# Attention, routed experts and a quantised feed-forward layer with reordered weights

A Trainium2 kernel in Tile, and a series of changes to it. Each change is traced through the code, then its result is given.

`attention_phase` projects each of four batches, runs causal attention over 16 heads with a stabilised softmax, routes tokens, and between batches reorders and rounds one feed-forward weight to e4m3 values, stored with its scales in DRAM tiles. `expert_phase` runs the shared and the eight expert networks on all tokens and adds the shared results and the experts' weighted results into `y`; `ffn_phase` then loads the rounded weights and applies the last layer. TensorE does the products into PSUM banks, VectorE and ScalarE evacuate them, GpSimd issues the indirect gathers, and the SP queue carries the plain DMAs. Buffers come from tile pools whose tags rotate through `bufs` slots. Tile derives semaphore waits from the recorded reads and writes of each tile, the DRAM tiles included.

## The inputs

The reference program's inputs, by name, type and shape:

~~~text
x: float32 [4, 512, 512]
cond_1: float32 [4, 1]
itok_B_0_6: int32 [4]
L0_cond_Wq: float32 [512, 512]
L0_cond_Wk: float32 [512, 512]
L0_cond_Wv: float32 [512, 512]
L0_cond_Wo: float32 [512, 512]
L0_ffn_gate_weight: float32 [64, 512]
L0_ffn_inv_mapping: int32 [8, 8]
L0_ffn_mask_up_W: float32 [8, 512, 8]
L0_ffn_gate_W: float32 [8, 352, 512]
L0_ffn_gate_qa: float32 [8, 8, 8, 512]
L0_ffn_gate_qb: float32 [8, 8, 352, 8]
L0_ffn_gate_scale: float32 [8, 352]
L0_ffn_up_W: float32 [8, 352, 512]
L0_ffn_up_qa: float32 [8, 8, 8, 512]
L0_ffn_up_qb: float32 [8, 8, 352, 8]
L0_ffn_up_scale: float32 [8, 352]
L0_ffn_down_W: float32 [8, 512, 352]
L0_ffn_down_qa: float32 [8, 8, 8, 352]
L0_ffn_down_qb: float32 [8, 8, 512, 8]
L0_ffn_down_scale: float32 [8, 512]
L0_ffn_sh_gate_W: float32 [704, 512]
L0_ffn_sh_up_W: float32 [704, 512]
L0_ffn_sh_down_W: float32 [512, 704]
L1_cond_W: float32 [512, 512]
L1_cond_A: float32 [8, 16, 512]
L1_cond_Bm: float32 [8, 512, 16]
L1_cond_scalings: float32 [8]
L1_ffn_w_gate: float32 [1408, 512]
L1_ffn_w_up: float32 [1408, 512]
L1_ffn_w_down: float32 [512, 1408]
L1_ffn_up_reorder_index: int32 [512]
L1_ffn_down_reorder_index: int32 [1408]
~~~

## The kernel

This version passes the check below.

~~~python
from contextlib import ExitStack
import concourse.bass as bass
import concourse.tile as tile
from concourse import bass_isa, mybir
from concourse.masks import make_identity
from concourse._compat import with_exitstack
F32 = mybir.dt.float32
BF = mybir.dt.bfloat16
I32 = mybir.dt.int32
AF = mybir.ActivationFunctionType
ALU = mybir.AluOpType
AX = mybir.AxisListType
PSUM = bass.MemoryType.PSUM
DRAM = bass.MemoryType.DRAM
P = 128
B, S, D = 4, 512, 512
T = B * S
NT = T // P
ND = D // P
NH, HD = 16, 32
E, F, K = 64, 8, 8
KR = 64
I0 = 352
TOPK = 6
I1 = 1408
NI = I1 // P
ITILES = [(0, 128), (128, 128), (256, 96)]
NCHUNK = [(0, 512), (512, 512), (1024, 384)]
BIG = 3.0e38
FP8_MAX = 448.0
EXP_BITS = 0x7F800000
ROUND = 1.5 * 2.0**20
LEAST_NORMAL = 2.0**-6
def round_e4m3(nc, out, v, tmp):
    nc.vector.tensor_scalar(
        tmp.bitcast(I32), v.bitcast(I32), EXP_BITS, None, ALU.bitwise_and
    )
    nc.vector.tensor_scalar(tmp, tmp, LEAST_NORMAL, ROUND, ALU.max, ALU.mult)
    nc.gpsimd.tensor_tensor(v, v, tmp, ALU.add)
    nc.vector.tensor_tensor(out, v, tmp, ALU.subtract)
@with_exitstack
def tile_kernel(ctx: ExitStack, tc: tile.TileContext, a: dict, out: bass.AP):
    nc = tc.nc
    V, A, G, PE = nc.vector, nc.scalar, nc.gpsimd, nc.tensor
    def transpose(o, i):
        if i.dtype == F32 and i.shape[-1] < P:
            PE.matmul(o, i, ident, start=True, stop=True)
        else:
            PE.transpose(o, i, ident if i.dtype == F32 else identb)
    dram = ctx.enter_context(tc.tile_pool(name="dram", bufs=1, space=DRAM))
    const = ctx.enter_context(tc.tile_pool(name="const", bufs=1))
    ident = const.tile([P, P], F32, name="ident")
    make_identity(nc, ident)
    identb = const.tile([P, P], BF, name="identb")
    V.tensor_copy(identb, ident)
    qg_d = dram.tile([D, I1], BF, name="qg_d")
    qu_d = dram.tile([D, I1], BF, name="qu_d")
    qd_d = dram.tile([I1, D], BF, name="qd_d")
    sg_d = dram.tile([1, I1], F32, name="sg_d")
    su_d = dram.tile([1, I1], F32, name="su_d")
    sd_d = dram.tile([1, D], F32, name="sd_d")
    hs_ctx = ExitStack()
    hpool = hs_ctx.enter_context(tc.tile_pool(name="hpool", bufs=1))
    hsT = hpool.tile([P, ND, T], F32, name="hsT")
    soft = hpool.tile([P, NT, E], F32, name="soft")
    share = hpool.tile([P, NT, F], F32, name="share")
    attention_phase(tc, a, hsT, soft, share, transpose,
                    dict(g=(qg_d, sg_d), u=(qu_d, su_d), d=(qd_d, sd_d)), dram)
    ypool = ctx.enter_context(tc.tile_pool(name="ypool", bufs=1, side="right"))
    y = ypool.tile([P, NT, D], F32, name="y")
    nc.sync.dma_start(y, a["x"].rearrange("(n p) d -> p n d", p=P))
    expert_phase(tc, a, hsT, soft, share, y, transpose)
    hs_ctx.close()
    ffn_phase(tc, a, y, out, transpose,
              dict(g=(qg_d, sg_d), u=(qu_d, su_d), d=(qd_d, sd_d)))
def attention_phase(tc, a, hsT, soft, share, transpose, quant, dram):
    nc = tc.nc
    V, A, G, PE = nc.vector, nc.scalar, nc.gpsimd, nc.tensor
    with ExitStack() as ctx:
        wp = ctx.enter_context(tc.tile_pool(name="aw", bufs=1))
        ap = ctx.enter_context(tc.tile_pool(name="aa", bufs=1))
        sp = ctx.enter_context(tc.tile_pool(name="as", bufs=3))
        pp = ctx.enter_context(tc.tile_pool(name="prep", bufs=1))
        ps_s = ctx.enter_context(tc.tile_pool(name="ps_s", bufs=3, space=PSUM))
        ps_t = ctx.enter_context(tc.tile_pool(name="ps_t", bufs=2, space=PSUM))
        ps_o = ctx.enter_context(tc.tile_pool(name="ps_o", bufs=1, space=PSUM))
        ps_m = ctx.enter_context(tc.tile_pool(name="ps_m", bufs=2, space=PSUM))
        def load_x(b):
            xT = ap.tile([P, ND, S], F32, tag="xT", name=f"xT_{b}", bufs=2)
            nc.sync.dma_start(
                xT, a["xT"][:, b * S : (b + 1) * S].rearrange("(c p) t -> p c t", p=P)
            )
            return xT
        w = {}
        xT = load_x(0)
        for n in ("Wq", "Wk", "Wv", "Wo"):
            w[n] = wp.tile([P, ND, D], F32, name=n)
            nc.sync.dma_start(w[n], a[n].rearrange("(c p) e -> p c e", p=P))
        wr = wp.tile([P, ND, E], F32, name="wr")
        nc.sync.dma_start(wr, a["gate_w"].rearrange("(c p) e -> p c e", p=P))
        nbeta = wp.tile([P, B], F32, name="nbeta")
        nc.sync.dma_start(nbeta, a["cond"].partition_broadcast(P))
        V.tensor_scalar(nbeta, nbeta, 4.0, -(HD**-0.5), ALU.min, ALU.mult)
        mask = wp.tile([P, S], F32, name="mask")
        G.memset(mask, 0.0)
        G.affine_select(
            out=mask, in_=mask, pattern=[[-1, S]], compare_op=ALU.is_ge, fill=BIG,
            base=S - P, channel_multiplier=1,
        )
        iota_i = wp.tile([P, 1], I32, name="iota_i")
        G.iota(iota_i, pattern=[[0, 1]], base=0, channel_multiplier=1)
        iota_f = wp.tile([P, 1], F32, name="iota_f")
        V.tensor_copy(iota_f, iota_i)
        inv_i = wp.tile([E, E], I32, name="inv_i")
        nc.sync.dma_start(inv_i, a["inv"].partition_broadcast(E))
        pick = wp.tile([E, E], F32, name="pick")
        V.tensor_copy(pick, inv_i)
        V.tensor_scalar(pick, pick, iota_f[:E], None, ALU.is_equal)
        up = wp.tile([P, ND], I32, name="up")
        nc.sync.dma_start(up, a["up_idx"])
        down = wp.tile([P, NI], I32, name="down")
        nc.sync.dma_start(down, a["down_idx"])
        down2 = wp.tile([P, NI], I32, name="down2")
        def gather(o, src, idx):
            G.indirect_dma_start(
                out=o, out_offset=None, in_=src,
                in_offset=bass.IndirectOffsetOnAxis(ap=idx, axis=0),
            )
        for c in range(NI):
            gather(down2[:, c : c + 1], a["down_row"], down[:, c : c + 1])
        def quantise_weight(name, stage, n_tiles, width):
            q_d, s_d = quant[name]
            am = pp.tile([P, width], F32, tag="am", name=f"am_{name}")
            V.tensor_reduce(
                am, stage.rearrange("p j n -> p n j"), AX.X, ALU.max,
                apply_absolute_value=True,
            )
            mx = pp.tile([P, width], F32, tag="mx", name=f"mx_{name}")
            G.partition_all_reduce(mx, am, P, bass_isa.ReduceOp.absmax)
            V.reciprocal(am, mx)
            V.tensor_scalar_mul(am, am, FP8_MAX)
            sc = pp.tile([1, width], F32, tag="sc", name=f"sc_{name}")
            V.tensor_scalar_mul(sc, mx[0:1], 1.0 / FP8_MAX)
            nc.sync.dma_start(s_d, sc)
            for j in range(n_tiles):
                V.tensor_tensor(stage[:, j], stage[:, j], am, ALU.mult)
                tmp = pp.tile([P, width], F32, tag="mx", name=f"tmp_{name}_{j}")
                q = pp.tile([P, width], BF, tag="q", name=f"q_{name}_{j}", bufs=2)
                round_e4m3(nc, q, stage[:, j], tmp)
                nc.sync.dma_start(q_d[j * P : (j + 1) * P, :], q)
        def prepare_up(name, src):
            scr = dram.tile([D, I1], F32, name=f"scr_{name}")
            for c in range(NI):
                wn = pp.tile([P, D], F32, tag="wn", name=f"wn_{name}_{c}", bufs=2)
                gather(wn, src, down2[:, c : c + 1])
                pt = ps_m.tile([P, ND, P], F32, tag="mm", name=f"wp_{name}_{c}")
                for h in range(ND):
                    transpose(pt[:, h], wn[:, h * P : (h + 1) * P])
                wt = pp.tile([P, ND, P], F32, tag="wt", name=f"wt_{name}_{c}", bufs=2)
                A.copy(wt, pt)
                nc.sync.dma_start(
                    scr[:, c * P : (c + 1) * P].rearrange("(h p) n -> p h n", p=P), wt
                )
            stage = pp.tile([P, ND, I1], F32, tag="stage", name=f"stage_{name}")
            for j in range(ND):
                gather(stage[:, j], scr, up[:, j : j + 1])
            quantise_weight(name, stage, ND, I1)
        def prepare_down():
            stage = pp.tile([P, NI, D], F32, tag="stage", name="stage_d")
            for c in range(NI):
                gather(stage[:, c], a["w_downT"], down[:, c : c + 1])
            quantise_weight("d", stage, NI, D)
        prepare = [
            lambda: prepare_up("g", a["w_gate"]),
            lambda: prepare_up("u", a["w_up"]),
            prepare_down,
        ]
        def project(b, xT):
            qT = ap.tile([P, ND, S], F32, tag="qT", name=f"qT_{b}")
            kT = ap.tile([P, ND, S], F32, tag="kT", name=f"kT_{b}")
            v = ap.tile([P, ND, D], F32, tag="v", name=f"v_{b}")
            for e in range(ND):
                cols = slice(e * P, (e + 1) * P)
                for n, dst in (("Wq", qT), ("Wk", kT), ("Wv", v)):
                    ps = ps_m.tile([P, S], F32, tag="mm", name=f"{n}_{b}_{e}")
                    for d in range(ND):
                        lhsT, rhs = w[n][:, d, cols], xT[:, d]
                        if n == "Wv":
                            lhsT, rhs = xT[:, d, cols], w[n][:, d]
                        PE.matmul(ps, lhsT, rhs, start=d == 0, stop=d == ND - 1)
                    if n == "Wq":
                        V.tensor_scalar_mul(dst[:, e], ps, nbeta[:, b : b + 1])
                    elif n == "Wk":
                        A.copy(dst[:, e], ps)
                    else:
                        V.tensor_copy(dst[:, e], ps)
            return qT, kT, v
        def attend(b, qT, kT, v):
            oT = ap.tile([P, ND, S], F32, tag="oT", name=f"oT_{b}")
            for i in range(ND):
                n = (i + 1) * P
                rows = slice(i * P, (i + 1) * P)
                least = sp.tile([P, NH], F32, tag="least", name=f"least_{b}_{i}")
                total = sp.tile([P, NH], F32, tag="total", name=f"total_{b}_{i}")
                po = ps_o.tile([P, NH, HD], F32, tag="o", name=f"po_{b}_{i}")
                def scores(h):
                    at, c = slice(32 * (h % 4), 32 * (h % 4) + 32), h // 4
                    ps = ps_s.tile([P, S], F32, tag="s", name=f"ps_{b}_{i}_{h}")
                    PE.matmul(ps[:, :n], qT[at, c, rows], kT[at, c, :n], start=True, stop=True)
                    s = sp.tile([P, S], F32, tag="s", name=f"s_{b}_{i}_{h}")
                    V.tensor_tensor_reduce(
                        out=s[:, :n], in0=ps[:, :n], in1=mask[:, S - n :], scale=1.0,
                        scalar=3.4e38, op0=ALU.add, op1=ALU.min,
                        accum_out=least[:, h : h + 1],
                    )
                    p = sp.tile([P, S], F32, tag="p", name=f"p_{b}_{i}_{h}")
                    A.activation(
                        p[:, :n], s[:, :n], AF.Exp, bias=least[:, h : h + 1], scale=-1.0,
                        accum_out=total[:, h : h + 1],
                    )
                    return p
                def values(h, p):
                    pt = ps_t.tile([P, ND, P], F32, tag="t", name=f"pt_{b}_{i}_{h}")
                    for kb in range(i + 1):
                        transpose(pt[:, kb], p[:, kb * P : (kb + 1) * P])
                    pT = sp.tile([P, ND, P], F32, tag="pT", name=f"pT_{b}_{i}_{h}")
                    V.tensor_copy(pT[:, : i + 1], pt[:, : i + 1])
                    for kb in range(i + 1):
                        PE.matmul(
                            po[:, h], pT[:, kb], v[:, kb, h * HD : (h + 1) * HD],
                            start=kb == 0, stop=kb == i,
                        )
                ahead = [scores(0), scores(1)]
                for h in range(NH):
                    if h + 2 < NH:
                        ahead.append(scores(h + 2))
                    values(h, ahead[h])
                V.reciprocal(total, total)
                o = sp.tile([P, NH, HD], F32, tag="o", name=f"o_{b}_{i}", bufs=2)
                V.tensor_tensor(
                    o, po, total.unsqueeze(2).to_broadcast([P, NH, HD]), ALU.mult
                )
                o = o.rearrange("p h d -> p (h d)")
                pt = ps_t.tile([P, ND, P], F32, tag="t", name=f"ot_{b}_{i}")
                for c in range(ND):
                    transpose(pt[:, c], o[:, c * P : (c + 1) * P])
                A.copy(oT[:, :, rows], pt)
            for e in range(ND):
                ps = ps_m.tile([P, S], F32, tag="mm", name=f"hs_{b}_{e}")
                for c in range(ND):
                    PE.matmul(
                        ps, w["Wo"][:, c, e * P : (e + 1) * P], oT[:, c],
                        start=c == 0, stop=c == ND - 1,
                    )
                A.copy(hsT[:, e, b * S : (b + 1) * S], ps)
        def softmax(o, src, groups, width, name):
            m = sp.tile([P, groups], F32, tag="sm_m", name=f"m_{name}", bufs=1)
            V.tensor_reduce(m, src, AX.X, ALU.max)
            V.tensor_tensor(
                o, src, m.unsqueeze(2).to_broadcast([P, groups, width]), ALU.subtract
            )
            A.activation(o, o, AF.Exp)
            V.tensor_reduce(m, o, AX.X, ALU.add)
            V.reciprocal(m, m)
            V.tensor_tensor(o, o, m.unsqueeze(2).to_broadcast([P, groups, width]), ALU.mult)
        def route(b):
            n = S // P
            lg = ps_m.tile([P, n, E], F32, tag="mm", name=f"lg_{b}")
            for t in range(n):
                for d in range(ND):
                    PE.matmul(
                        lg[:, t], hsT[:, d, b * S + t * P : b * S + (t + 1) * P], wr[:, d],
                        start=d == 0, stop=d == ND - 1,
                    )
            prob = sp.tile([P, n, E + 2], F32, tag="prob", name=f"prob_{b}", bufs=1)
            V.memset(prob[:, :, E:], -1.0)
            lgs = sp.tile([P, n, E], F32, tag="lgs", name=f"lgs_{b}", bufs=1)
            V.tensor_copy(lgs, lg)
            softmax(prob[:, :, :E], lgs, n, E, f"r{b}")
            top = sp.tile([P, n, 8], F32, tag="top", name=f"top_{b}", bufs=1)
            left = sp.tile([P, n, E + 2], F32, tag="left", name=f"left_{b}", bufs=1)
            for t in range(n):
                V.max(top[:, t], prob[:, t, :E])
            V.memset(top[:, :, TOPK:], -1.0)
            for t in range(n):
                V.match_replace(left[:, t], top[:, t], prob[:, t], -2.0)
            dense = sp.tile([P, n, E], F32, tag="dense", name=f"dense_{b}", bufs=1)
            V.scalar_tensor_tensor(
                dense, left[:, :, :E], 0.0, prob[:, :, :E], ALU.is_lt, ALU.mult
            )
            pt = ps_m.tile([E, n, P], F32, tag="mm", name=f"dt_{b}")
            for t in range(n):
                transpose(pt[:, t], dense[:, t])
            dT = sp.tile([E, n, P], F32, tag="dT", name=f"dT_{b}", bufs=1)
            V.tensor_copy(dT, pt)
            pf = ps_m.tile([P, n, E], F32, tag="mm", name=f"pf_{b}")
            for t in range(n):
                PE.matmul(pf[:, t], dT[:, t], pick, start=True, stop=True)
            flat = sp.tile([P, n * F, K], F32, tag="flat", name=f"flat_{b}", bufs=1)
            V.tensor_copy(flat, pf.rearrange("p t (f k) -> p (t f) k", k=K))
            rows = slice(b * n, (b + 1) * n)
            V.tensor_reduce(
                share[:, rows].rearrange("p t f -> p (t f)"), flat, AX.X, ALU.add
            )
            far = sp.tile([P, n * F, K], F32, tag="lgs", name=f"far_{b}", bufs=1)
            V.tensor_scalar(far, flat, 0.0, -1.0e9, ALU.is_equal, ALU.mult)
            V.tensor_tensor(flat, flat, far, ALU.add)
            softmax(
                soft[:, rows].rearrange("p t (f k) -> p (t f) k", k=K), flat, n * F, K, f"s{b}"
            )
        heads = project(0, xT)
        for b in range(B):
            nxt = load_x(b + 1) if b + 1 < B else None
            attend(b, *heads)
            if b < len(prepare):
                prepare[b]()
            if nxt is not None:
                heads = project(b + 1, nxt)
            route(b)
def expert_phase(tc, a, hsT, soft, share, y, transpose):
    nc = tc.nc
    V, A, G, PE = nc.vector, nc.scalar, nc.gpsimd, nc.tensor
    with ExitStack() as ctx:
        cp = ctx.enter_context(tc.tile_pool(name="ec", bufs=1))
        wp = ctx.enter_context(tc.tile_pool(name="ew", bufs=2))
        sp = ctx.enter_context(tc.tile_pool(name="es", bufs=2))
        ps_g = ctx.enter_context(tc.tile_pool(name="ps_g", bufs=2, space=PSUM))
        ps_m = ctx.enter_context(tc.tile_pool(name="ps_m2", bufs=2, space=PSUM))
        ps_y = ctx.enter_context(tc.tile_pool(name="ps_y", bufs=2, space=PSUM))
        spread = cp.tile([K, 2, K, 8], F32, name="spread")
        G.memset(spread, 0.0)
        G.affine_select(
            out=spread, in_=spread, pattern=[[0, 2], [1, K], [0, 8]],
            compare_op=ALU.not_equal, fill=1.0, base=0, channel_multiplier=-1,
        )
        spread = spread.rearrange("k g j r -> k (g j r)")
        def load(shape, src, tag, name):
            t = wp.tile(shape, F32, tag=tag, name=name)
            nc.sync.dma_start(t, src)
            return t
        def load_inner(width, src, tag, name):
            t = wp.tile([P, 3, width], F32, tag=tag, name=name)
            nc.sync.dma_start(t[:, 0:2], src[0 : 2 * P].rearrange("(c p) h -> p c h", p=P))
            nc.sync.dma_start(t[: I0 - 2 * P, 2], src[2 * P : I0])
            return t
        def load_dense(name, g, u, d):
            w = {}
            for n, src in (("g", g), ("u", u)):
                w[n] = load([P, ND, I0], src.rearrange("(c p) i -> p c i", p=P), "w" + n, n + name)
            w["d"] = load_inner(D, d, "wd", "d" + name)
            return w
        def load_expert(f):
            n = f"_{f}"
            w = load_dense(n, a["gWT"][f], a["uWT"][f], a["dWT"][f])
            w["mu"] = load([K, D], a["muT"][f], "mu", "mu" + n)
            w["qa"] = load([P, ND, P], a["qaT"][f].rearrange("(c p) m -> p c m", p=P), "qa", "qa" + n)
            w["dqa"] = load_inner(KR, a["dqaT"][f], "dqa", "dqa" + n)
            qb = load([P, I0], a["qbT"][f], "qb", "qb" + n)
            s = wp.tile([P, I0], F32, tag="gs", name="gs" + n)
            nc.sync.dma_start(s[0:KR], a["gate_s"][f].partition_broadcast(KR))
            nc.sync.dma_start(s[KR:], a["up_s"][f].partition_broadcast(KR))
            G.tensor_tensor(qb, qb, s, ALU.mult)
            w["qb"] = qb
            dqb = load([KR, D], a["dqbT"][f], "dqb", "dqb" + n)
            s = load([KR, D], a["down_s"][f].partition_broadcast(KR), "ds", "ds" + n)
            G.tensor_tensor(dqb, dqb, s, ALU.mult)
            w["dqb"] = dqb
            return w
        def front(f, w, blk):
            n = f"_{f}_{blk}"
            cols = slice(blk * S, (blk + 1) * S)
            pw = ps_m.tile([K, ND, P], F32, tag="mm", name="pw" + n)
            for t in range(ND):
                transpose(pw[:, t], soft[:, blk * ND + t, f * K : (f + 1) * K])
            wT = sp.tile([K, S], F32, tag="wT", name="wT" + n)
            A.copy(wT, pw.rearrange("k t c -> k (t c)"))
            ps = ps_m.tile([P, S], F32, tag="mm", name="pe" + n)
            PE.matmul(ps, spread, wT, start=True, stop=True)
            wide = sp.tile([P, S], F32, tag="wide", name="wide" + n)
            A.copy(wide, ps)
            xe = sp.tile([P, ND, S], F32, tag="xe", name="xe" + n)
            for h in range(ND):
                ps = ps_m.tile([P, S], F32, tag="mm", name=f"px{n}_{h}")
                PE.matmul(ps, w["mu"][:, h * P : (h + 1) * P], wT, start=True, stop=True)
                V.tensor_tensor(xe[:, h], ps, hsT[:, h, cols], ALU.add)
            ps = ps_m.tile([P, S], F32, tag="mm", name="pa" + n)
            for h in range(ND):
                PE.matmul(ps, w["qa"][:, h], xe[:, h], start=h == 0, stop=h == ND - 1)
            aw = sp.tile([P, S], F32, tag="aw", name="aw" + n)
            V.tensor_tensor(aw, ps, wide, ALU.mult)
            return xe, aw, wide
        def inner(n, w, x, aw):
            h = sp.tile([P, 3, S], F32, tag="h", name="h" + n)
            for c, (i0, m) in enumerate(ITILES):
                pair = []
                for g, at in (("g", slice(0, KR)), ("u", slice(KR, P))):
                    ps = ps_g.tile([P, S], F32, tag=g, name=f"p{g}{n}_{c}")
                    for d in range(ND):
                        PE.matmul(
                            ps[:m], w[g][:, d, i0 : i0 + m], x[:, d],
                            start=d == 0, stop=aw is None and d == ND - 1,
                        )
                    if aw is not None:
                        PE.matmul(
                            ps[:m], w["qb"][at, i0 : i0 + m], aw[at], start=False, stop=True
                        )
                    pair.append(ps)
                sg = sp.tile([P, S], F32, tag="sg", name=f"sg{n}_{c}")
                A.activation(sg[:m], pair[0][:m], AF.Silu)
                V.tensor_tensor(h[:m, c], sg[:m], pair[1][:m], ALU.mult)
            return h
        def back(n, w, h, blk, wide, f):
            awd = None
            if wide is not None:
                ps = ps_m.tile([KR, S], F32, tag="mm", name="pd" + n)
                for c, (_, m) in enumerate(ITILES):
                    PE.matmul(ps, w["dqa"][:m, c], h[:m, c], start=c == 0, stop=c == 2)
                awd = sp.tile([KR, S], F32, tag="awd", name="awd" + n)
                V.tensor_tensor(awd, ps, wide[:KR], ALU.mult)
            for t in range(ND):
                cols = slice(t * P, (t + 1) * P)
                ps = ps_y.tile([P, D], F32, tag="y", name=f"py{n}_{t}")
                for c, (_, m) in enumerate(ITILES):
                    PE.matmul(
                        ps, h[:m, c, cols], w["d"][:m, c],
                        start=c == 0, stop=awd is None and c == 2,
                    )
                if awd is not None:
                    PE.matmul(ps, awd[:, cols], w["dqb"], start=False, stop=True)
                row = blk * ND + t
                if f is None:
                    V.tensor_tensor(y[:, row], ps, y[:, row], ALU.add)
                else:
                    V.scalar_tensor_tensor(
                        y[:, row], ps, share[:, row, f : f + 1], y[:, row], ALU.mult, ALU.add
                    )
        for s in range(2):
            i = slice(s * I0, (s + 1) * I0)
            w = load_dense(f"_s{s}", a["sgT"][:, i], a["suT"][:, i], a["sdT"][i])
            for blk in range(B):
                n = f"_s{s}_{blk}"
                h = inner(n, w, hsT[:, :, blk * S : (blk + 1) * S], None)
                back(n, w, h, blk, None, None)
        steps = [(f, blk) for f in range(F) for blk in range(B)]
        w = load_expert(0)
        nxt = front(0, w, 0)
        for at, (f, blk) in enumerate(steps):
            n = f"_{f}_{blk}"
            w_now, (xe, aw, wide) = w, nxt
            h = inner(n, w_now, xe, aw)
            if at + 1 < len(steps):
                if blk == B - 1:
                    w = load_expert(f + 1)
                nxt = front(steps[at + 1][0], w, steps[at + 1][1])
            back(n, w_now, h, blk, wide, f)
def ffn_phase(tc, a, y, out, transpose, quant):
    nc = tc.nc
    V, A, G, PE = nc.vector, nc.scalar, nc.gpsimd, nc.tensor
    with ExitStack() as ctx:
        wp = ctx.enter_context(tc.tile_pool(name="fw", bufs=1))
        bp = ctx.enter_context(tc.tile_pool(name="fb", bufs=2))
        sp = ctx.enter_context(tc.tile_pool(name="fs", bufs=2))
        ps_m = ctx.enter_context(tc.tile_pool(name="ps_m3", bufs=2, space=PSUM))
        ps_t = ctx.enter_context(tc.tile_pool(name="ps_t3", bufs=2, space=PSUM))
        ps_g = ctx.enter_context(tc.tile_pool(name="ps_g3", bufs=3, space=PSUM))
        ps_y = ctx.enter_context(tc.tile_pool(name="ps_y3", bufs=1, space=PSUM))
        iota_i = wp.tile([P, 1], I32, name="iota_i3")
        G.iota(iota_i, pattern=[[0, 1]], base=0, channel_multiplier=1)
        iota_f = wp.tile([P, 1], F32, name="iota_f3")
        V.tensor_copy(iota_f, iota_i)
        idx_i = wp.tile([P, D], I32, name="idx_i")
        nc.sync.dma_start(idx_i, a["up_row"].partition_broadcast(P))
        idx_f = wp.tile([P, D], F32, name="idx_f")
        V.tensor_copy(idx_f, idx_i)
        hot = wp.tile([P, ND, D], F32, name="hot")
        for c in range(ND):
            V.tensor_scalar(
                hot[:, c], idx_f, float(c * P), iota_f, ALU.subtract, ALU.is_equal
            )
        wc = wp.tile([P, ND, D], F32, name="wc")
        nc.sync.dma_start(wc, a["Wc"].rearrange("(c p) d -> p c d", p=P))
        bm = wp.tile([P, ND, P], F32, name="bm")
        nc.sync.dma_start(bm, a["Bm"].rearrange("(c p) m -> p c m", p=P))
        at = wp.tile([P, ND, P], F32, name="at")
        nc.sync.dma_start(at, a["AT"].rearrange("(c p) m -> p c m", p=P))
        wcT = wp.tile([P, ND, D], F32, name="wcT")
        for d in range(ND):
            ps = ps_m.tile([P, D], F32, tag="mm", name=f"pwc_{d}")
            for c in range(ND):
                PE.matmul(
                    ps, wc[:, c, d * P : (d + 1) * P], hot[:, c], start=c == 0, stop=c == ND - 1
                )
            A.copy(wcT[:, d], ps)
        bmT = wp.tile([P, D], F32, name="bmT")
        ps = ps_m.tile([P, D], F32, tag="mm", name="pbm")
        for c in range(ND):
            PE.matmul(ps, bm[:, c], hot[:, c], start=c == 0, stop=c == ND - 1)
        A.copy(bmT, ps)
        sel_i = wp.tile([P, B], I32, name="sel_i")
        nc.sync.dma_start(sel_i, a["itok"].partition_broadcast(P))
        gain = wp.tile([P, B], F32, name="gain")
        V.tensor_copy(gain, sel_i)
        V.tensor_scalar(iota_i, iota_i, 4, None, ALU.logical_shift_right)
        mine = wp.tile([P, 1], F32, name="mine")
        V.tensor_copy(mine, iota_i)
        scal = wp.tile([P, 1], F32, name="scal")
        nc.sync.dma_start(scal, a["scalings"].unsqueeze(1).to_broadcast([8, 16]))
        V.tensor_scalar(gain, gain, mine, scal, ALU.is_equal, ALU.mult)
        qw, sw = {}, {}
        for n in ("g", "u"):
            q_d, s_d = quant[n]
            qw[n] = wp.tile([P, ND, I1], BF, name="qw" + n)
            nc.sync.dma_start(qw[n], q_d.rearrange("(c p) n -> p c n", p=P))
            sw[n] = wp.tile([P, I1], F32, name="sw" + n)
            nc.sync.dma_start(sw[n], s_d.to_broadcast([P, I1]))
        q_d, s_d = quant["d"]
        qw["d"] = wp.tile([P, NI, D], BF, name="qwd")
        nc.sync.dma_start(qw["d"], q_d.rearrange("(c p) n -> p c n", p=P))
        sw["d"] = wp.tile([P, D], F32, name="swd")
        nc.sync.dma_start(sw["d"], s_d.to_broadcast([P, D]))
        def scales(src, tag, n):
            inv = sp.tile([P, 1], F32, tag=tag + "i", name=f"{tag}i{n}")
            s = sp.tile([P, 1], F32, tag=tag + "s", name=f"{tag}s{n}")
            V.tensor_reduce(s, src, AX.X, ALU.max, apply_absolute_value=True)
            V.reciprocal(inv, s)
            V.tensor_scalar_mul(inv, inv, FP8_MAX)
            V.tensor_scalar_mul(s, s, 1.0 / FP8_MAX)
            return inv, s
        def linear(b):
            xT = bp.tile([P, ND, S], F32, tag="xT", name=f"x1T_{b}", bufs=1)
            for t in range(ND):
                pt = ps_m.tile([P, ND, P], F32, tag="mm", name=f"xt_{b}_{t}")
                for d in range(ND):
                    transpose(pt[:, d], y[:, b * ND + t, d * P : (d + 1) * P])
                A.copy(xT[:, :, t * P : (t + 1) * P], pt)
            ps = ps_m.tile([P, S], F32, tag="mm", name=f"xa_{b}")
            for d in range(ND):
                PE.matmul(ps, at[:, d], xT[:, d], start=d == 0, stop=d == ND - 1)
            xa = bp.tile([P, S], F32, tag="xa", name=f"xas_{b}")
            V.tensor_scalar_mul(xa, ps, gain[:, b : b + 1])
            done = []
            for t in range(ND):
                n = f"_{b}_{t}"
                cols = slice(t * P, (t + 1) * P)
                ps = ps_m.tile([P, D], F32, tag="mm", name="xr" + n)
                for d in range(ND):
                    PE.matmul(ps, xT[:, d, cols], wcT[:, d], start=d == 0, stop=False)
                PE.matmul(ps, xa[:, cols], bmT, start=False, stop=True)
                inv, s = scales(ps, f"x{t}", n)
                v = sp.tile([P, D], F32, tag="xv", name="xv" + n)
                A.activation(v, ps, AF.Copy, scale=inv)
                tmp = sp.tile([P, D], F32, tag="xm", name="xm" + n)
                q = sp.tile([P, D], BF, tag="xq", name="xq" + n)
                round_e4m3(nc, q, v, tmp)
                pt = ps_t.tile([P, ND, P], BF, tag="t", name="xqt" + n)
                for d in range(ND):
                    transpose(pt[:, d], q[:, d * P : (d + 1) * P])
                qT = bp.tile([P, ND, P], BF, tag=f"xqT{t}", name="xqT" + n)
                V.tensor_copy(qT, pt)
                done.append((qT, s))
            return done
        def up(n, qT, s):
            h = sp.tile([P, I1], F32, tag="h", name="h3" + n)
            for c, (i0, m) in enumerate(NCHUNK):
                cols = slice(i0, i0 + m)
                half = {}
                for g in ("g", "u"):
                    ps = ps_g.tile([P, 512], F32, tag="gu", name=f"p{g}3{n}_{c}")
                    for d in range(ND):
                        PE.matmul(
                            ps[:, :m], qT[:, d], qw[g][:, d, cols], start=d == 0, stop=d == ND - 1
                        )
                    half[g] = sp.tile([P, 512], F32, tag="half" + g, name=f"{g}3{n}_{c}")
                    V.tensor_tensor(half[g][:, :m], ps[:, :m], sw[g][:, cols], ALU.mult)
                A.activation(half["g"][:, :m], half["g"][:, :m], AF.Silu, scale=s)
                G.tensor_tensor(h[:, cols], half["g"][:, :m], half["u"][:, :m], ALU.mult)
            return h
        def down(n, h, s, row):
            inv, st = scales(h, "t", n)
            V.tensor_tensor(st, st, s, ALU.mult)
            A.activation(h, h, AF.Copy, scale=inv)
            tmp = sp.tile([P, I1], F32, tag="tm", name="tm" + n, bufs=1)
            q = sp.tile([P, I1], BF, tag="tq", name="tq" + n)
            round_e4m3(nc, q, h, tmp)
            qT = sp.tile([P, NI, P], BF, tag="tqT", name="tqT" + n)
            for c0, c1 in ((0, 8), (8, NI)):
                pt = ps_t.tile([P, 8, P], BF, tag="t", name=f"tqt{n}_{c0}")
                for c in range(c0, c1):
                    transpose(pt[:, c - c0], q[:, c * P : (c + 1) * P])
                A.copy(qT[:, c0:c1], pt[:, : c1 - c0])
            ps = ps_y.tile([P, D], F32, tag="y", name="py3" + n)
            for c in range(NI):
                PE.matmul(ps, qT[:, c], qw["d"][:, c], start=c == 0, stop=c == NI - 1)
            o = sp.tile([P, D], F32, tag="o", name="o3" + n)
            V.scalar_tensor_tensor(o, ps, st, sw["d"], ALU.mult, ALU.mult)
            G.tensor_tensor(o, o, y[:, row], ALU.add)
            nc.sync.dma_start(out[row * P : (row + 1) * P, :], o)
        pending = None
        nxt = linear(0)
        for b in range(B):
            rows = nxt
            for t in range(ND):
                n = f"_{b}_{t}"
                h = up(n, *rows[t])
                if pending is not None:
                    down(*pending)
                pending = (n, h, rows[t][1], b * ND + t)
                if t == 1 and b + 1 < B:
                    nxt = linear(b + 1)
        down(*pending)
def layouts(i):
    import numpy as np
    def t(x, *axes):
        return np.ascontiguousarray(np.transpose(x, axes or None))
    f = "L0_ffn_"
    x = np.asarray(i["x"]).reshape(T, D)
    qa = [t(i[f + n + "_qa"].reshape(F, KR, D), 0, 2, 1) for n in ("gate", "up")]
    qb = [t(i[f + n + "_qb"], 0, 1, 3, 2).reshape(F, KR, I0) for n in ("gate", "up")]
    down = i["L1_ffn_down_reorder_index"]
    return {
        "x": x,
        "xT": t(x),
        "cond": i["cond_1"].reshape(B),
        "itok": i["itok_B_0_6"],
        "Wq": t(i["L0_cond_Wq"]),
        "Wk": t(i["L0_cond_Wk"]),
        "Wv": t(i["L0_cond_Wv"]),
        "Wo": t(i["L0_cond_Wo"]),
        "gate_w": t(i[f + "gate_weight"]),
        "inv": i[f + "inv_mapping"].reshape(E),
        "muT": t(i[f + "mask_up_W"], 0, 2, 1),
        "gWT": t(i[f + "gate_W"], 0, 2, 1),
        "uWT": t(i[f + "up_W"], 0, 2, 1),
        "dWT": t(i[f + "down_W"], 0, 2, 1),
        "qaT": np.concatenate(qa, axis=2),
        "qbT": np.concatenate(qb, axis=1),
        "dqaT": t(i[f + "down_qa"].reshape(F, KR, I0), 0, 2, 1),
        "dqbT": t(i[f + "down_qb"], 0, 1, 3, 2).reshape(F, KR, D),
        "gate_s": i[f + "gate_scale"],
        "up_s": i[f + "up_scale"],
        "down_s": i[f + "down_scale"],
        "sgT": t(i[f + "sh_gate_W"]),
        "suT": t(i[f + "sh_up_W"]),
        "sdT": t(i[f + "sh_down_W"]),
        "Wc": i["L1_cond_W"],
        "AT": t(i["L1_cond_A"].reshape(P, D)),
        "Bm": t(i["L1_cond_Bm"], 1, 0, 2).reshape(D, P),
        "scalings": i["L1_cond_scalings"],
        "w_gate": i["L1_ffn_w_gate"],
        "w_up": i["L1_ffn_w_up"],
        "w_downT": t(i["L1_ffn_w_down"]),
        "up_row": i["L1_ffn_up_reorder_index"],
        "up_idx": t(i["L1_ffn_up_reorder_index"].reshape(ND, P)),
        "down_row": down.reshape(I1, 1),
        "down_idx": t(down.reshape(NI, P)),
    }
def kernel(**inputs):
    import numpy as np
    import concourse.bacc as bacc
    from concourse.bass_utils import run_bass_kernel_spmd
    arrays = layouts({k: np.asarray(v) for k, v in inputs.items()})
    nc = bacc.Bacc("TRN2", target_bir_lowering=False, num_devices=1)
    maps, aps = {}, {}
    for name, v in arrays.items():
        v = np.ascontiguousarray(v)
        maps[f"in_{name}"] = v
        aps[name] = nc.dram_tensor(
            f"in_{name}", v.shape, mybir.dt.from_np(v.dtype), kind="ExternalInput"
        ).ap()
    out = nc.dram_tensor("out", (T, D), F32, kind="ExternalOutput").ap()
    with tile.TileContext(nc) as tc:
        tile_kernel(tc, aps, out)
    r = run_bass_kernel_spmd(nc, [maps], core_ids=[0])
    return r.results[0]["out"].reshape(B, S, D)
~~~

## The check

Each version is built for the chip and then run in the instruction-level simulator with its race detector on. The run must end, and the outputs must be finite and agree with the reference within bounds. A version can fail by a data race (a PSUM bank conflict among them), a semaphore race, a deadlock, NaN or inf, wrong values, a read of memory that it has not written, or a refusal by the build. The simulator fills memory that was never written with NaN and refuses most reads of bytes that still belong to an earlier tile. Tile gives a tile its slot at its first write; tiles of one tag take their slots in the order in which the code first writes them, while other ready work may be reordered; a deadlock over slots is found when the kernel is built.

## Change 1, to the kernel above

~~~diff
--- before.py
+++ after.py
@@ -1,4 +1,5 @@
 from contextlib import ExitStack
+from itertools import chain
 import concourse.bass as bass
 import concourse.tile as tile
 from concourse import bass_isa, mybir
@@ -143,6 +144,7 @@
             V.tensor_scalar_mul(sc, mx[0:1], 1.0 / FP8_MAX)
             nc.sync.dma_start(s_d, sc)
             for j in range(n_tiles):
+                yield
                 V.tensor_tensor(stage[:, j], stage[:, j], am, ALU.mult)
                 tmp = pp.tile([P, width], F32, tag="mx", name=f"tmp_{name}_{j}")
                 q = pp.tile([P, width], BF, tag="q", name=f"q_{name}_{j}", bufs=2)
@@ -161,6 +163,7 @@
                 nc.sync.dma_start(
                     scr[:, c * P : (c + 1) * P].rearrange("(h p) n -> p h n", p=P), wt
                 )
+                yield
             stage = pp.tile([P, ND, I1], F32, tag="stage", name=f"stage_{name}")
             for j in range(ND):
                 gather(stage[:, j], scr, up[:, j : j + 1])
@@ -169,12 +172,11 @@
             stage = pp.tile([P, NI, D], F32, tag="stage", name="stage_d")
             for c in range(NI):
                 gather(stage[:, c], a["w_downT"], down[:, c : c + 1])
-            quantise_weight("d", stage, NI, D)
-        prepare = [
-            lambda: prepare_up("g", a["w_gate"]),
-            lambda: prepare_up("u", a["w_up"]),
-            prepare_down,
-        ]
+            yield
+            yield from quantise_weight("d", stage, NI, D)
+        prepare = chain(
+            prepare_up("g", a["w_gate"]), prepare_up("u", a["w_up"]), prepare_down()
+        )
         def project(b, xT):
             qT = ap.tile([P, ND, S], F32, tag="qT", name=f"qT_{b}")
             kT = ap.tile([P, ND, S], F32, tag="kT", name=f"kT_{b}")
@@ -235,6 +237,8 @@
                     if h + 2 < NH:
                         ahead.append(scores(h + 2))
                     values(h, ahead[h])
+                    if h % 4 == 3:
+                        next(prepare, None)
                 V.reciprocal(total, total)
                 o = sp.tile([P, NH, HD], F32, tag="o", name=f"o_{b}_{i}", bufs=2)
                 V.tensor_tensor(
@@ -312,11 +316,11 @@
         for b in range(B):
             nxt = load_x(b + 1) if b + 1 < B else None
             attend(b, *heads)
-            if b < len(prepare):
-                prepare[b]()
             if nxt is not None:
                 heads = project(b + 1, nxt)
             route(b)
+        for _ in prepare:
+            pass
 def expert_phase(tc, a, hsT, soft, share, y, transpose):
     nc = tc.nc
     V, A, G, PE = nc.vector, nc.scalar, nc.gpsimd, nc.tensor
~~~

The change turns quantise_weight, prepare_up and prepare_down into generators chained as prepare, which attend advances after every fourth head and a loop drains after the last batch. Two things are to be checked: whether the pp tiles held across a yield keep their contents until their last reads, and whether the body of quantise_weight runs for all three weights, so that ffn_phase loads written scales and quantised weights.

`prepare_up` gathers `wn`, fills `pt`, copies to `wt` and issues the store to `scr` before each `yield`, so all readers of these tiles are traced within one step. For weight `d`, `stage` and `am` are read through eleven passes of `for j in range(n_tiles):`. `chain` runs one generator at a time and `attend` takes no tile from `pp`, so their single slots are not asked for in between. Those contents hold.

`quantise_weight` now contains `yield`, so a call to it only builds a generator object, and none of its lines run until the object is iterated. `prepare_down` iterates it with `yield from`. `prepare_up` ends in the plain call `quantise_weight(name, stage, ND, I1)` and drops the object. For `g` and `u`, `nc.sync.dma_start(s_d, sc)` and the four stores into `q_d` are therefore never issued; draining `prepare` cannot reach a dropped object.

In `ffn_phase`, `for n in ("g", "u"):` starts with `qg_d`. Its load into `qw[n]` reads 512 by 1408 elements that were never written, which the simulator holds as NaN.

Verdict: it produces NaN or inf.

Result: the version produced NaN or inf.

~~~text
NonfiniteError: qg_d_67 has 720896 nan elements, 100%
~~~

## Change 2, to the kernel above

~~~diff
--- before.py
+++ after.py
@@ -43,10 +43,7 @@
     nc = tc.nc
     V, A, G, PE = nc.vector, nc.scalar, nc.gpsimd, nc.tensor
     def transpose(o, i):
-        if i.dtype == F32 and i.shape[-1] < P:
-            PE.matmul(o, i, ident, start=True, stop=True)
-        else:
-            PE.transpose(o, i, ident if i.dtype == F32 else identb)
+        PE.transpose(o, i, ident if i.dtype == F32 else identb)
     dram = ctx.enter_context(tc.tile_pool(name="dram", bufs=1, space=DRAM))
     const = ctx.enter_context(tc.tile_pool(name="const", bufs=1))
     ident = const.tile([P, P], F32, name="ident")
@@ -59,6 +56,8 @@
     sg_d = dram.tile([1, I1], F32, name="sg_d")
     su_d = dram.tile([1, I1], F32, name="su_d")
     sd_d = dram.tile([1, D], F32, name="sd_d")
+    ypool = ctx.enter_context(tc.tile_pool(name="ypool", bufs=1))
+    y = ypool.tile([P, NT, D], F32, name="y")
     hs_ctx = ExitStack()
     hpool = hs_ctx.enter_context(tc.tile_pool(name="hpool", bufs=1))
     hsT = hpool.tile([P, ND, T], F32, name="hsT")
~~~

The change sends every transpose through PE.transpose and opens a ypool with a tile y before hpool, leaving the later right-side ypool and y in place. Two things are to be checked: whether PE.transpose gives the right result for F32 inputs narrower than P, and whether everything reserved in SBUF during attention_phase and expert_phase, the earlier ypool included, fits in a partition.

The narrow F32 inputs are `dense[:, t]`, 128 by 64, and the slices of `soft`, 128 by 8. A PE transpose computes `in.T @ identity`; with 128 input partitions and the 128 by 128 `ident` it gives 64 by 128 and 8 by 128, the shapes of `pt[:, t]` and `pw[:, t]`. This place holds.

The early `y` is `[P, NT, D]` F32, 16 * 512 * 4 bytes, so its pool reserves 32 KiB per partition and stays open in `ctx`. `const` takes 0.75 KiB and `hpool` 36.5. Inside `attention_phase`, `aw` takes at least 35 KiB (four 8 KiB weights, `mask`, `wr`), `aa` 48 and `as` at least 29. That is at least 181.25 KiB before `prep` is opened.

`prep` needs 22 KiB for `stage`, 16.5 for `am`, `mx` and `sc`, 5.5 for two `q`, and 8 for two `wn` and two `wt`: 52 KiB. The sum is at least 233.25 KiB. The Trainium skill's page "SBUF — State Buffer" gives 224 KiB per partition, about 208 usable. `prep` cannot be placed.

Verdict: the build refuses it.

Result: the version was refused by the build.

~~~text
ValueError: Not enough space for pool "prep" with 52 kb per partition, max_allocated=0 in MemoryType.SB. There was 25.15625 kb per partition left
  Pool allocated at kernel.py:82
  line 671, in kernel: tile_kernel(tc, aps, out)
~~~

## Change 3, to the kernel above

~~~diff
--- before.py
+++ after.py
@@ -43,10 +43,7 @@
     nc = tc.nc
     V, A, G, PE = nc.vector, nc.scalar, nc.gpsimd, nc.tensor
     def transpose(o, i):
-        if i.dtype == F32 and i.shape[-1] < P:
-            PE.matmul(o, i, ident, start=True, stop=True)
-        else:
-            PE.transpose(o, i, ident if i.dtype == F32 else identb)
+        PE.transpose(o, i, ident if i.dtype == F32 else identb)
     dram = ctx.enter_context(tc.tile_pool(name="dram", bufs=1, space=DRAM))
     const = ctx.enter_context(tc.tile_pool(name="const", bufs=1))
     ident = const.tile([P, P], F32, name="ident")
~~~

The change removes the matmul branch from transpose, so that F32 inputs narrower than P also go through PE.transpose. Two things are to be checked: whether PE.transpose with the full ident accepts and correctly transposes the narrow slices of dense and soft, and whether the blocks packed into one bank of pt and pw all keep their data until they are copied out.

Two calls pass F32 inputs narrower than 128: `transpose(pt[:, t], dense[:, t])` with 128 by 64, and the one in `front` with a 128 by 8 slice of `soft`. A PE transpose is a matmul in transpose mode computing `in.T @ identity`. The contraction runs over the 128 partitions that both operands have, and `ident` supplies 128 columns, so the outputs are 64 by 128 and 8 by 128. `pt` is `[E, n, P]` and `pw` is `[K, ND, P]`, so each block matches and the full `ident` is the right operand.

Four blocks of 128 F32 values fill 2048 bytes, exactly one bank. The Trainium skill's page "PSUM — Partial Sum Buffer" says that a first matmul clears only the written bits of the bank, not its data, and that four transposes packed into one bank are sound because nothing accumulates. The blocks occupy disjoint columns, and 4-byte elements are not paired into words.

`V.tensor_copy(dT, pt)` and `A.copy(wT, pw.rearrange("k t c -> k (t c)"))` read after the loops, and Tile makes each wait for its four writers. Every block reaches its copy intact.

Verdict: it passes the check.

Result: the version passed the check.

## Change 4, on top of change 3

~~~diff
--- before.py
+++ after.py
@@ -56,6 +56,8 @@
     sg_d = dram.tile([1, I1], F32, name="sg_d")
     su_d = dram.tile([1, I1], F32, name="su_d")
     sd_d = dram.tile([1, D], F32, name="sd_d")
+    ypool = ctx.enter_context(tc.tile_pool(name="ypool", bufs=1))
+    y = ypool.tile([P, NT, D], F32, name="y")
     hs_ctx = ExitStack()
     hpool = hs_ctx.enter_context(tc.tile_pool(name="hpool", bufs=1))
     hsT = hpool.tile([P, ND, T], F32, name="hsT")
@@ -63,8 +65,6 @@
     share = hpool.tile([P, NT, F], F32, name="share")
     attention_phase(tc, a, hsT, soft, share, transpose,
                     dict(g=(qg_d, sg_d), u=(qu_d, su_d), d=(qd_d, sd_d)), dram)
-    ypool = ctx.enter_context(tc.tile_pool(name="ypool", bufs=1, side="right"))
-    y = ypool.tile([P, NT, D], F32, name="y")
     nc.sync.dma_start(y, a["x"].rearrange("(n p) d -> p n d", p=P))
     expert_phase(tc, a, hsT, soft, share, y, transpose)
     hs_ctx.close()
@@ -118,13 +118,16 @@
         down = wp.tile([P, NI], I32, name="down")
         nc.sync.dma_start(down, a["down_idx"])
         down2 = wp.tile([P, NI], I32, name="down2")
+        for c in range(NI):
+            G.indirect_dma_start(
+                out=down2[:, c : c + 1], out_offset=None, in_=a["down_row"],
+                in_offset=bass.IndirectOffsetOnAxis(ap=down[:, c : c + 1], axis=0),
+            )
         def gather(o, src, idx):
             G.indirect_dma_start(
                 out=o, out_offset=None, in_=src,
                 in_offset=bass.IndirectOffsetOnAxis(ap=idx, axis=0),
             )
-        for c in range(NI):
-            gather(down2[:, c : c + 1], a["down_row"], down[:, c : c + 1])
         def quantise_weight(name, stage, n_tiles, width):
             q_d, s_d = quant[name]
             am = pp.tile([P, width], F32, tag="am", name=f"am_{name}")
@@ -305,15 +308,13 @@
             softmax(
                 soft[:, rows].rearrange("p t (f k) -> p (t f) k", k=K), flat, n * F, K, f"s{b}"
             )
-        heads = project(0, xT)
         for b in range(B):
             nxt = load_x(b + 1) if b + 1 < B else None
-            attend(b, *heads)
+            attend(b, *project(b, xT))
             if b < len(prepare):
                 prepare[b]()
-            if nxt is not None:
-                heads = project(b + 1, nxt)
             route(b)
+            xT = nxt
 def expert_phase(tc, a, hsT, soft, share, y, transpose):
     nc = tc.nc
     V, A, G, PE = nc.vector, nc.scalar, nc.gpsimd, nc.tensor
~~~

The change opens ypool and y before hpool instead of after attention_phase, writes the down2 gathers out in line, and calls project for each batch inside the loop just before attend. Two things are to be checked: whether xT holds batch b whenever project(b, xT) reads it, and whether ypool fits in SBUF beside hpool and all the pools of attention_phase.

`xT = load_x(0)` stands before the loop. Iteration `b` issues `load_x(b + 1)` while `b + 1 < B`, evaluates `project(b, xT)` as an argument of `attend`, and ends with `xT = nxt`. The tag `xT` has `bufs=2`, so batch `b` and batch `b + 1` lie in different slots, and the slot for `b + 1` last served `project(b - 1, xT)`, traced one iteration before. `project` reads batch `b` each time. The in-line gathers write the 11 columns of `down2` from the same source and offsets.

`y` is 16 * 512 F32 values per partition, 32 KiB, and `ypool` now opens before `attention_phase` and stays open through it. Beside it stand `const` with 0.75 KiB, `hpool` with 36.5, `aw` with at least 35, `aa` with 48 and `as` with at least 29. The sum is at least 181.25 KiB.

The next pool, `prep`, needs 22 KiB for `stage`, 16.5 for `am`, `mx` and `sc`, 5.5 for the two `q` and 8 for the pairs `wn` and `wt`: 52 KiB. The total of at least 233.25 KiB exceeds even the 224 KiB of SRAM that a partition has, so `prep` cannot be placed.

Verdict: the build refuses it.

Result: the version was refused by the build.

~~~text
ValueError: Not enough space for pool "prep" with 52 kb per partition, max_allocated=0 in MemoryType.SB. There was 25.15625 kb per partition left
  Pool allocated at kernel.py:80
  line 670, in kernel: tile_kernel(tc, aps, out)
~~~

## Change 5, on top of change 3

This one passes the check and is taken as given; a later change starts from it.

~~~diff
--- before.py
+++ after.py
@@ -118,13 +118,16 @@
         down = wp.tile([P, NI], I32, name="down")
         nc.sync.dma_start(down, a["down_idx"])
         down2 = wp.tile([P, NI], I32, name="down2")
+        for c in range(NI):
+            G.indirect_dma_start(
+                out=down2[:, c : c + 1], out_offset=None, in_=a["down_row"],
+                in_offset=bass.IndirectOffsetOnAxis(ap=down[:, c : c + 1], axis=0),
+            )
         def gather(o, src, idx):
             G.indirect_dma_start(
                 out=o, out_offset=None, in_=src,
                 in_offset=bass.IndirectOffsetOnAxis(ap=idx, axis=0),
             )
-        for c in range(NI):
-            gather(down2[:, c : c + 1], a["down_row"], down[:, c : c + 1])
         def quantise_weight(name, stage, n_tiles, width):
             q_d, s_d = quant[name]
             am = pp.tile([P, width], F32, tag="am", name=f"am_{name}")
~~~

## Change 6, on top of change 5

~~~diff
--- before.py
+++ after.py
@@ -308,15 +308,13 @@
             softmax(
                 soft[:, rows].rearrange("p t (f k) -> p (t f) k", k=K), flat, n * F, K, f"s{b}"
             )
-        heads = project(0, xT)
         for b in range(B):
             nxt = load_x(b + 1) if b + 1 < B else None
-            attend(b, *heads)
+            attend(b, *project(b, xT))
             if b < len(prepare):
                 prepare[b]()
-            if nxt is not None:
-                heads = project(b + 1, nxt)
             route(b)
+            xT = nxt
 def expert_phase(tc, a, hsT, soft, share, y, transpose):
     nc = tc.nc
     V, A, G, PE = nc.vector, nc.scalar, nc.gpsimd, nc.tensor
~~~

The change moves the projection of each batch to the start of its own loop iteration, directly before attend, and passes the next input on through xT = nxt. Two things are to be checked: whether project(b, xT) always reads the tile that load_x(b) filled, and whether the single slots of qT, kT and v are released by attend before the next project writes them.

Before the loop `xT` is the tile of `load_x(0)`. Iteration `b` sets `nxt = load_x(b + 1)`, evaluates `project(b, xT)`, and ends with `xT = nxt`, so `xT` names the tile of `load_x(b)` in each of the four iterations; `None` is assigned only after batch 3. The tag has `bufs=2`. `xT_{b+1}` takes the slot of `xT_{b-1}`, whose last readers are the matmuls of `project(b - 1, xT)`, traced one iteration before. The load waits for those reads, and `project` waits for its own load.

`qT`, `kT` and `v` have one slot each in `ap`. Their last readers for batch `b` are the score matmuls and the `po` matmuls of `attend`, down to row block 3 and head 15. `project` for `b + 1` stands one iteration later, so its first writes wait for those reads.

The readers need nothing from the next projection, so no circle arises. The two `mm` slots of `ps_m` are also evacuated: `prepare[b]()` and `route(b)` copy each of their `mm` tiles out of PSUM before `project` takes its own.

Verdict: it passes the check.

Result: the version passed the check.

## Change 7, to the kernel above

~~~diff
--- before.py
+++ after.py
@@ -1,4 +1,5 @@
 from contextlib import ExitStack
+from itertools import chain
 import concourse.bass as bass
 import concourse.tile as tile
 from concourse import bass_isa, mybir
@@ -143,6 +144,7 @@
             V.tensor_scalar_mul(sc, mx[0:1], 1.0 / FP8_MAX)
             nc.sync.dma_start(s_d, sc)
             for j in range(n_tiles):
+                yield
                 V.tensor_tensor(stage[:, j], stage[:, j], am, ALU.mult)
                 tmp = pp.tile([P, width], F32, tag="mx", name=f"tmp_{name}_{j}")
                 q = pp.tile([P, width], BF, tag="q", name=f"q_{name}_{j}", bufs=2)
@@ -161,20 +163,21 @@
                 nc.sync.dma_start(
                     scr[:, c * P : (c + 1) * P].rearrange("(h p) n -> p h n", p=P), wt
                 )
+                yield
             stage = pp.tile([P, ND, I1], F32, tag="stage", name=f"stage_{name}")
             for j in range(ND):
                 gather(stage[:, j], scr, up[:, j : j + 1])
-            quantise_weight(name, stage, ND, I1)
+            yield
+            yield from quantise_weight(name, stage, ND, I1)
         def prepare_down():
             stage = pp.tile([P, NI, D], F32, tag="stage", name="stage_d")
             for c in range(NI):
                 gather(stage[:, c], a["w_downT"], down[:, c : c + 1])
-            quantise_weight("d", stage, NI, D)
-        prepare = [
-            lambda: prepare_up("g", a["w_gate"]),
-            lambda: prepare_up("u", a["w_up"]),
-            prepare_down,
-        ]
+            yield
+            yield from quantise_weight("d", stage, NI, D)
+        prepare = chain(
+            prepare_up("g", a["w_gate"]), prepare_up("u", a["w_up"]), prepare_down()
+        )
         def project(b, xT):
             qT = ap.tile([P, ND, S], F32, tag="qT", name=f"qT_{b}")
             kT = ap.tile([P, ND, S], F32, tag="kT", name=f"kT_{b}")
@@ -235,6 +238,8 @@
                     if h + 2 < NH:
                         ahead.append(scores(h + 2))
                     values(h, ahead[h])
+                    if h % 4 == 3:
+                        next(prepare, None)
                 V.reciprocal(total, total)
                 o = sp.tile([P, NH, HD], F32, tag="o", name=f"o_{b}_{i}", bufs=2)
                 V.tensor_tensor(
@@ -312,11 +317,11 @@
         for b in range(B):
             nxt = load_x(b + 1) if b + 1 < B else None
             attend(b, *heads)
-            if b < len(prepare):
-                prepare[b]()
             if nxt is not None:
                 heads = project(b + 1, nxt)
             route(b)
+        for _ in prepare:
+            pass
 def expert_phase(tc, a, hsT, soft, share, y, transpose):
     nc = tc.nc
     V, A, G, PE = nc.vector, nc.scalar, nc.gpsimd, nc.tensor
~~~

The change turns weight preparation into generators chained as prepare, advanced by attend after every fourth head and drained after the batch loop. Two things are to be checked: whether stage, am and the tiles of tag mx keep valid contents and obtainable slots across the yields, and whether all the bodies run to their end, so that the quantised weights and scales are written before ffn_phase loads them.

`stage` and `am` have one slot each in `pp`. `chain` starts the next generator only when the one before has ended, so `stage_u` is first written after every read of `stage_g`, and likewise for `am`. Tag `mx` holds `mx_{name}` until `V.reciprocal` and the `sc` multiply have read it, both before the first `yield` of the loop; each `tmp` is read for the last time by the `ALU.subtract` in its own pass. `attend` takes nothing from `pp`, and each `pt` that `prepare_up` takes from `ps_m` is copied to `wt` before its `yield`. Contents and slots hold.

`prepare_up` yields 11 times for chunks, once after filling `stage` and 4 times through `yield from`: 16. Two of them give 32, and `prepare_down` adds 1 + 11, so there are 44 yields and the 45th `next` ends the chain. `attend` calls it at heads 3, 7, 11 and 15 of 4 row blocks in 4 batches, 64 times.

All stores into `s_d` and `q_d` are thus traced before `ffn_phase`, and Tile makes its loads wait for them on the DRAM tiles.

Verdict: it passes the check.

Result: the version passed the check.

## Change 8, to the kernel above

~~~diff
--- before.py
+++ after.py
@@ -59,6 +59,8 @@
     sg_d = dram.tile([1, I1], F32, name="sg_d")
     su_d = dram.tile([1, I1], F32, name="su_d")
     sd_d = dram.tile([1, D], F32, name="sd_d")
+    ypool = ctx.enter_context(tc.tile_pool(name="ypool", bufs=1))
+    y = ypool.tile([P, NT, D], F32, name="y")
     hs_ctx = ExitStack()
     hpool = hs_ctx.enter_context(tc.tile_pool(name="hpool", bufs=1))
     hsT = hpool.tile([P, ND, T], F32, name="hsT")
~~~

The change opens a ypool with a tile y before hpool, while the later right-side ypool and its y stay in place. Two things are to be checked: whether the y passed to expert_phase and ffn_phase is the one into which x is loaded, and whether SBUF holds the earlier ypool together with all the other pools open during attention_phase and expert_phase.

After the change `y = ypool.tile([P, NT, D], F32, name="y")` stands in the code twice. The second, from the pool with `side="right"`, follows `attention_phase` and rebinds both names. `nc.sync.dma_start(y, a["x"].rearrange("(n p) d -> p n d", p=P))` comes next, and `expert_phase` and `ffn_phase` receive that same tile. The loaded `y` is the one they use.

The first pool was entered into `ctx`, so it stays open until `tile_kernel` ends, although the name is rebound. Its one tag is 16 * 512 * 4 bytes, 32 KiB per partition. With it stand `const` at 0.75 KiB and `hpool` at 36.5 (`hsT` 32, `soft` 4, `share` 0.5). `attention_phase` then opens `aw` with at least 35 KiB, `aa` with 48 and `as` with at least 29, which makes at least 181.25.

`prep` follows with 52 KiB: `stage` 22, `am`, `mx` and `sc` 5.5 each, two `q` 5.5, two `wn` and two `wt` 8. The sum of at least 233.25 KiB is above the 224 KiB of a partition, of which about 208 are usable. `prep` has no room.

Verdict: the build refuses it.

Result: the version was refused by the build.

~~~text
ValueError: Not enough space for pool "prep" with 52 kb per partition, max_allocated=0 in MemoryType.SB. There was 25.15625 kb per partition left
  Pool allocated at kernel.py:85
  line 674, in kernel: tile_kernel(tc, aps, out)
~~~

## Change 9, on top of change 7

~~~diff
--- before.py
+++ after.py
@@ -320,8 +320,6 @@
             if nxt is not None:
                 heads = project(b + 1, nxt)
             route(b)
-        for _ in prepare:
-            pass
 def expert_phase(tc, a, hsT, soft, share, y, transpose):
     nc = tc.nc
     V, A, G, PE = nc.vector, nc.scalar, nc.gpsimd, nc.tensor
~~~

The change removes the loop that drained prepare after the last batch, leaving next(prepare, None) in attend as its only driver. Two things are to be checked: whether the calls in attend are enough to carry all three generators past their last yield to their end, and whether every write of the quantised weights and scales is issued before ffn_phase loads them.

`if h % 4 == 3:` is true for heads 3, 7, 11 and 15, so one row block makes 4 calls of `next(prepare, None)`, one batch 16 and four batches 64. `prepare_up` yields 11 times in its chunk loop, once after the gathers into `stage`, and `ND` = 4 times in `quantise_weight`: 16. Two weights make 32. `prepare_down` yields once and then `NI` = 11 times, 12 in all. The sum is 44.

The `yield` stands at the top of the `j` loop, so after the 44th the body for `j` = 10 of weight `d` is still to run. Call 45 runs it and exhausts `chain`. That call falls in batch 2, row block 3, head 3, and the remaining 19 calls return `None`. The calls in `attend` carry every generator to its end.

The last store into `qd_d` is therefore issued inside `attention_phase`, ahead of `expert_phase` and `ffn_phase`. The loads into `qw` and `sw` read the same DRAM tiles, so Tile makes each wait for the stores it depends on. `ffn_phase` finds all six tiles written.

Verdict: it passes the check.

Result: the version passed the check.

## Change 10, on top of change 7

~~~diff
--- before.py
+++ after.py
@@ -163,7 +163,6 @@
                 nc.sync.dma_start(
                     scr[:, c * P : (c + 1) * P].rearrange("(h p) n -> p h n", p=P), wt
                 )
-                yield
             stage = pp.tile([P, ND, I1], F32, tag="stage", name=f"stage_{name}")
             for j in range(ND):
                 gather(stage[:, j], scr, up[:, j : j + 1])
~~~

The change removes the yield after each chunk of prepare_up, so that one step of prepare gathers, transposes and stores all NI chunks and then fills stage. Two things are to be checked: whether the slots of wn, wt and the ps_m tag mm can rotate through all chunks between two heads of attend, and whether prepare still reaches its end with every chunk of scr written before stage is gathered.

The first step runs at batch 0, row block 0, head 3. The twelve `mm` tiles of `project` have been evacuated by then, and `attend` takes `mm` only for `hs_` after its row blocks, so both `ps_m` slots can serve the chunks. Chunk `c` reuses the slots of chunk `c - 2`: `wn` is released by four transposes, `pt` by `A.copy(wt, pt)`, `wt` by the store to `scr`. All of these are traced earlier and none waits for chunk `c`. The live `p` tiles of heads 4 and 5 lie in `sp`, which `prepare` does not use. The rotation through 11 chunks closes no circle.

`prepare_up` now yields once after filling `stage` and four times in `quantise_weight`, 5 in all. Two of them and the 12 of `prepare_down` make 22, so call 23 of the 64 in `attend` ends the chain.

The 11 stores each write 128 columns of all 512 rows, which covers the 1408 columns of `scr`. `gather(stage[:, j], scr, up[:, j : j + 1])` reads that DRAM tile after them in the code, and Tile makes it wait for their completion.

Verdict: it passes the check.

Result: the version passed the check.
